# A change to a kernel

A Trainium2 kernel in raw Bass. Each change is traced through the code before it is run; then its result is given, and at the end why.

## The kernel

This version passes the check below. Parts that the changes do not touch are left out, as marked.

~~~python
from contextlib import ExitStack
import concourse.bass as bass
from concourse import mybir
F32 = mybir.dt.float32
BF16 = mybir.dt.bfloat16
I32 = mybir.dt.int32
ALU = mybir.AluOpType
ACT = mybir.ActivationFunctionType
AX_X = mybir.AxisListType.X
P = 128
EPS = 1e-5
TINY = 1e-20
TILES = 4
GROUP = TILES * P
U = 4
KEEP = 3
WIN = 64
BEYOND = 64
WIDE = 256
EARLY = 3
QUAD = 32
ROWS0 = 2
ROWS1 = 20
PAIRS1 = 16
NODEQ = 2
def node_tiles(i):
    return 2 if ROWS0 <= i < PAIRS1 else 1 if ROWS0 <= i < ROWS1 else 0
def gnn_kernel(nc, E, x, xt, src, src_rows, dst, dst_rows, ea, W1, b1, g1, be1, W2, b2, g2, be2, Wl, bl, out):
    N, F = x.shape
    NI, FE = ea.shape[0], ea.shape[1] // 2
    H2 = W2.shape[1] // P
    NT = 25
    PN = N // NT
    NG = NI * U
    assert F == P and FE * 2 == P and NT * PN == N and H2 == 2
    assert (NG - 1) * GROUP < E <= NG * GROUP
    YROWS = 25 * P
    NB = (N + WIDE) // WIDE
    NAGG = NB * WIDE
    assert NAGG >= N + WIN and NI % 2 == 0
    CH = 4 * PN
    CHUNKS = [(c, min(CH, N - c)) for c in range(0, N, CH)]
    NC = len(CHUNKS)
    DVE_MEAN = 2
    DVE_RELU = 4
    DVE_NORM = [0, 0, 0, 0, 2, 2, 1]
    BATCH = [(t, min(4, NT - t)) for t in range(0, NT, 4)]
    XLOADS = [BATCH[0:1], BATCH[1:2], BATCH[2:4], BATCH[4:]]
    YSAVES = [BATCH[0:2], BATCH[2:4], BATCH[4:6], BATCH[6:]]
    ytab = nc.dram_tensor("ytab", (YROWS, F), F32, kind="Internal").ap()
    h2x_dram = nc.dram_tensor("h2x_dram", (P, H2, N), F32, kind="Internal").ap()
    spill = nc.dram_tensor("spill", (NI, P, TILES * F), F32, kind="Internal").ap()
    rc_dram = nc.dram_tensor("rc_dram", (N,), F32, kind="Internal").ap()
    hot_dram = nc.dram_tensor("hot_dram", (NI, P, U * TILES * WIN), BF16, kind="Internal").ap()
    ctx = ExitStack()
    with ctx:
        def sb(name, shape, dt=F32):
            return ctx.enter_context(nc.sbuf_tensor(name, shape, dt))
        def pb(name, shape):
            return ctx.enter_context(nc.psum_tensor(name, shape, F32))
        def sem(name):
            return ctx.enter_context(nc.semaphore(name))
        GF = TILES * F
        res = sb("res", [P, NI * KEEP * GF])
        work = sb("work", [P, 6, GF])
        away = [work[:, 0, :], work[:, 1, :]]
        folded = [work[:, 3, 2 * F:3 * F], work[:, 3, 3 * F:4 * F]]
        gdiag = work[:, 3, 3 * F:4 * F]
        mx = work[:, 0:4, :]
        onesf = work[:, 3, F:2 * F]
        back = work[:, 4, :]
        work2 = sb("work2", [P, 4, TILES * WIN])
        eat = [work2[:, :, :].rearrange("p q e -> p (q e)"), work[:, 4:6, :].rearrange("p a f -> p (a f)")]
# ... lines 74 to 77 left out
        hotb2 = work[:, 5, :].bitcast(BF16).rearrange("p (q w) -> p q w", q=U)
        agg = sb("agg", [P, NAGG])
        cnt = sb("cnt", [P, NAGG])
        srci = sb("srci", [P, TILES, NG], I32)
# ... lines 82 to 96 left out
        RCN = NI // 2 - 5
        XTP = NT // RCN
        RCP = 5
        RCW = N // RCP
        CUTS = [(0, PN // 16 * 16), (PN // 16 * 16, PN)]
        NODEIN = 16 * ((H2 + len(CUTS)) * (RCN + 1) + 3 + 3 * H2)
        TAB = 16 * (len(CUTS) * len(YSAVES) + 1)
# ... lines 104 to 106 left out
        giota = hotb[:, :, :].rearrange("p q w -> p (q w)").bitcast(F32)
        at = NI * KEEP * GF
        def tail(n):
            nonlocal at
            at -= n
            return res[:, at:at + n]
        ysb = tail(NT * F)
        NODES = range(ROWS0, ROWS1)
        NODEAT = [P * sum(node_tiles(m) for m in range(i)) for i in range(ROWS1 + 1)]
        srcz = tail(NODEAT[-1] // 2).bitcast(BF16)
        TAB0 = at
        xt0 = tail(N)
        XT0 = at
        dsti = tail(TILES * NG)
        drow = tail(GROUP)
# ... lines 122 to 129 left out
        near = 0
        def head(n):
            nonlocal near
            near += n
            return res[:, near - n:near]
        h2 = head(H2 * N)
        xn = head(NT * F)
        w2 = head(H2 * P)
        wl = head(H2 * F)
        blr = head(F)
        zo = head(NT * F)
        h2r = head(H2 * N)
        z = head(NT * F)
        bs2 = head(NC * 6)
        sm2 = head(2 * NC)
        junk = head(4 * CH)
        bs3 = head(NT * 6)
        mv3 = head(NT * 2)
        rs3 = head(NT)
        nm3 = head(NT)
        colh = head(16)
        mv2 = head(2 * H2)
        assert H2 * N + NT * F + (H2 + H2 + 1) * P <= 9 * KEEP * GF and near <= (NI - 3) * KEEP * GF
        XP = 20
        XW = XP * NT
        XSTEPS = [(h, k, min(XP, PN - k)) for k in range(0, PN, XP) for h in range(H2)]
        w2x = agg[:, 0:H2 * P]
        h2x = agg[:, 3 * GF:3 * GF + XW]
        xgt = [agg[:, (1 + k) * GF:(2 + k) * GF] for k in range(2)]
        sq = [agg[:, (4 + k) * GF:(5 + k) * GF] for k in range(2)]
        assert XW <= 512 and len(XSTEPS) <= XT0 // (KEEP * GF) - 1
        psT = [pb(f"psT{i}", [P, 512]) for i in range(2)]
        psH = [pb(f"psH{i}", [P, GF]) for i in range(2)]
        psC = [pb(f"psC{i}", [P, GF]) for i in range(2)]
        psS = pb("psS", [P, 512])
        psX = pb("psX", [P, 512])
        psA = [psH[0], psH[1], psC[0], psC[1]]
        psP = [psH[0], psH[1], psT[0], psC[1]]
        gram = psT[0][:, F:2 * F]
        iotap = psC[0][:, U * WIN:(U + 1) * WIN]
        nodep = psC[0][0:PN, (U + 1) * WIN:(U + 1) * WIN + NT]
        NODECUT = [(t, t + 5) for t in range(0, NT, 5)]
        NB5 = len(NODECUT)
        NODEROWS = 12
        srcn = res[:, NODEROWS * KEEP * GF:NODEROWS * KEEP * GF + NODEAT[-1]]
        LONE = TAB0 - NT * P
        lone_hot = res[:, LONE:TAB0]
        pair_hot = res[:, LONE - 2 * NT * P:LONE]
        assert LONE - 2 * NT * P >= PAIRS1 * KEEP * GF and LONE >= ROWS1 * KEEP * GF
        assert NODEROWS * KEEP * GF + NODEAT[-1] <= PAIRS1 * KEEP * GF
        def node_chunk(i, b):
            t0, t1 = NODECUT[b]
            w = node_tiles(i) * P
            return (pair_hot if i < PAIRS1 else lone_hot)[0:PN, t0 * w:t1 * w]
        PRODUCTS = [(0, q) for q in range(U)] + [(1, 0)]
        for i in range(1, NI):
            order = [(i, 1), (i, 2), (i, 3)] + ([(i + 1, 0)] if i + 1 < NI else [])
            PRODUCTS += order if i not in NODES else order[1:] + order[:1]
        def products_through(i, q):
            return PRODUCTS.index((i, q)) + 1
        negu = psX[:, 0:F].unsqueeze(1).broadcast_to([P, TILES, F])
        COLS = [(k, min(512, NAGG - k)) for k in range(0, NAGG, 512)]
        psK = [psT[1], psC[0], psH[0]]
        assert NG <= P and WIN * U <= 512
        BANK = [psT[0], psT[1], psS] + psA
        s_x = [sem(f"x_loaded{k}") for k in range(len(XLOADS))]
        s_w1x = sem("w1x_loaded")
        s_w = sem("w_loaded")
        s_rows = sem("dst_loaded")
        s_src = sem("src_loaded")
        s_node = sem("node_numbers_ready")
        s_srcb = sem("src_rows_spread")
        s_srcz = sem("src_rows_less_partition")
        consts_kept = sem("constants_in_psum")
        nhot_ready = sem("node_onehots_ready")
        nhot_used = sem("node_onehots_used")
        rows_kept = sem("node_rows_turned_copied")
        rows_added = sem("node_rows_added")
        s_cols = sem("cols_loaded")
        s_ident = sem("ident_ready")
        s_pool = sem("pool_chain")
        s_wsgn = sem("w1_signed")
        s_dv = sem("dve_chain")
        s_rowf = sem("rows_as_float")
        s_rowt = sem("rows_turned")
        s_idx = sem("indices_ready")
        s_wide = sem("widest_window_ready")
        s_yps = sem("y_psum")
        s_ysb = sem("y_ready")
        s_zr = sem("zeros_ready")
        s_tab = sem("table_written")
        x_ps = sem("w2_x_psum")
        x_out = sem("w2_x_copied")
        x_saved = sem("w2_x_saved")
        ea_loaded = [sem(f"ea_loaded{i}") for i in range(2)]
        prod_ready = sem("ea_product_ready")
        gathered = [[sem(f"gathered{p}_{i}") for i in range(U)] for p in range(2)]
        x_gathered = [sem(f"x_rows_gathered{i}") for i in range(EARLY)]
        xg_turned = sem("x_rows_turned")
# ... lines 229 to 295 left out
        def c(i, n=1):
            return col[:, i:i + n]
        def resg(i, q):
            return res[:, bass.ds((i * KEEP + q) * GF, GF)]
        def slot(i, par, q):
            return resg(i, q) if q < KEEP else away[par]
        def tiles(g):
            return g.rearrange("p (j f) -> p j f", j=TILES)
        def first(i, q, back_by):
            return isinstance(i, int) and U * i + q < back_by
        def normalise(act, b, zv, zov):
            t0, n = BATCH[b]
            act.wait_ge(s_ln, b + 1)
            for t in range(t0, t0 + n - DVE_NORM[b]):
                act.activation(zov[:, t, :], zv[:, t, :], ACT.Identity, bias=nm3[0:PN, t:t + 1],
                               scale=rs3[0:PN, t:t + 1]).then_inc(s_zo, 1)
        def counts_out(q):
            q.dma_start(cntc[0:PN, :], cnt[0:1, 0:N]).then_inc(s_cc, 16)
        def counts_to_dram(q):
            q.wait_ge(s_rc, 2)
            q.dma_start(rc_dram.rearrange("(p t) -> p t", t=NT), cntc[0:PN, :]).then_inc(s_rcd, 16)
        def counts_back(q, k):
            if k == 0:
                q.wait_ge(s_rcd, 16)
                q.wait_ge(agg_set, 2)
            cut = slice(k * RCW, (k + 1) * RCW)
            q.dma_start(cnt[:, cut], rc_dram[cut].partition_broadcast(P)).then_inc(s_rcb, 16)
        def invert_counts(dve):
            dve.wait_ge(s_cc, 16)
            dve.tensor_scalar(cntc[0:PN, :], cntc[0:PN, :], 1.0, None, ALU.max).then_inc(s_rc, 1)
            dve.wait_ge(s_rc, 1)
            dve.reciprocal(cntc[0:PN, :], cntc[0:PN, :]).then_inc(s_rc, 1)
        def general(dve, resg):
            iota0, now = giota[:, 0:WIDE], giota[:, WIDE:2 * WIDE]
            dve.tensor_copy(work[0:1, 2, 0:NG], basei[0:1, :]).then_inc(g_base, 1)
            dve.wait_ge(agg_set, 2)
            dve.memset(agg[:, :], 0.0)
            dve.memset(cnt[:, :], 0.0)
            dve.wait_ge(hot_back[0], 16)
# ... lines 335 to 339 left out
            with dve.Fori(0, NI) as i:
                for q in range(U):
                    g = U * i + q
                    if q == KEEP:
                        dve.wait_ge(g_back, 16 * (i + 1))
                    dve.tensor_tensor(tiles(mx[:, 0, :]), tiles(resg(i, q) if q < KEEP else back), negu, ALU.max
                                      ).then_inc(g_m, 1)
                    dve.wait_ge(g_iota, (NB + 1) * g + 1)
                    dve.tensor_copy(now, iota0).then_inc(g_iota, 1)
                    with dve.Fori(0, NB) as b:
# ... lines 350 to 356 left out
                        dve.wait_ge(g_summed, NB * g + b + 1)
                        a = agg[:, bass.ds(b * WIDE, WIDE)]
                        n = cnt[:, bass.ds(b * WIDE, WIDE)]
                        dve.tensor_tensor(a, a, psH[0][:, 0:WIDE], ALU.add)
                        dve.tensor_tensor(n, n, psH[1][:, 0:WIDE], ALU.add).then_inc(g_added, 1)
                        dve.wait_ge(g_added, NB * g + b + 1)
            none = res[:, NI * KEEP * GF - NAGG:NI * KEEP * GF]
            dve.tensor_scalar(none, cnt[:, :], 0.0, None, ALU.is_equal).then_inc(g_added, 1)
            dve.wait_ge(g_added, NB * NG + 1)
            dve.sem_inc(s_masked, 1)
            dve.tensor_scalar(none, none, c(C_U), -1.0, ALU.mult, ALU.mult).then_inc(g_added, 1)
            dve.wait_ge(g_added, NB * NG + 2)
            dve.tensor_tensor(agg[:, :], agg[:, :], none, ALU.add)
            invert_counts(dve)
            dve.drain().then_inc(sums_over, 1)
        block = ctx.enter_context(nc.Block())
        @block.sync
        def _(sp):
# ... lines 375 to 388 left out
            def load_ea(i, par):
                if not first(i, 0, 2 * U):
                    sp.wait_ge(prod_ready, max(products_through(i - 2, q) for q in range(U)))
                sp.dma_start(eat[par], ea[bass.ds(i, 1), :, :].rearrange("i p e -> (i p) e")).then_inc(ea_loaded[par], 16)
            def spill_out(i, par):
                sp.wait_ge(h_ready, U * i + U)
                sp.dma_start(spill[bass.ds(i, 1), :, :].rearrange("a p f -> (a p) f"), away[par]).then_inc(spilled[par], 16)
# ... lines 396 to 405 left out
            for k, v in enumerate((g2, be2, b2)):
                for h in range(H2):
                    sp.dma_start(k2[:, 2 * k + h:2 * k + h + 1],
                                 v[h * P:(h + 1) * P].rearrange("(p a) -> p a", a=1)).then_inc(s_nodein, 16)
# ... lines 410 to 419 left out
            def load_hot(i, par):
                sp.dma_start((hotb, hotb2)[par][:, :, :].rearrange("p q w -> p (q w)"),
                             hot_dram[bass.ds(i, 1), :, :].rearrange("a p w -> (a p) w")
                             ).then_inc(hot_back[par], 16)
            def load_back(i):
                sp.wait_ge(m_ready, U * i + 1)
                sp.sem_inc(slot_passed, 1)
                sp.wait_ge(reload, 16 * (i + 1))
                sp.sem_inc(slot_passed, 1)
                sp.dma_start(resg(i, 0), spill[bass.ds(i + 1, 1), :, :].rearrange("a p f -> (a p) f")
                             ).then_inc(reload, 16)
            h2v = h2.rearrange("p (h t c) -> p h t c", h=H2, t=NT)
            xnv2 = xn[0:PN, :].rearrange("p (t f) -> p t f", t=NT)
            def load_nodes(k, half):
                for h in range(H2 if half == 0 else 0):
                    sp.dma_start(h2v[:, h, bass.ds(k * XTP, XTP), :],
                                 h2x_dram[:, h, bass.ds(k * XTP * PN, XTP * PN)].rearrange("p (t c) -> p t c", c=PN)
                                 ).then_inc(s_nodein, 16)
                if half == 1:
                    for a, b in CUTS:
                        sp.dma_start(xnv2[a:b, bass.ds(k * XTP, XTP), :],
                                     x[bass.ds(k * XTP * PN, XTP * PN), :].rearrange("(t p) f -> p t f", p=PN)[a:b]
                                     ).then_inc(s_nodein, 16)
            def load_rest():
                for h in range(H2):
                    sp.dma_start(h2v[:, h, RCN * XTP:NT, :],
                                 h2x_dram[:, h, RCN * XTP * PN:N].rearrange("p (t c) -> p t c", c=PN)
                                 ).then_inc(s_nodein, 16)
                for a, b in CUTS:
                    sp.dma_start(xnv2[a:b, RCN * XTP:NT, :],
                                 x[RCN * XTP * PN:N, :].rearrange("(t p) f -> p t f", p=PN)[a:b]).then_inc(s_nodein, 16)
            def load_weights():
                sp.dma_start(w2, W2[F:2 * F, :]).then_inc(s_nodein, 16)
                sp.dma_start(wl.rearrange("p (k c) -> p k c", k=H2), Wl.rearrange("(k p) c -> p k c", k=H2)
                             ).then_inc(s_nodein, 16)
                sp.dma_start(blr[0:PN, :], bl.partition_broadcast(PN)).then_inc(s_nodein, 16)
# ... lines 456 to 460 left out
            sp.wait_ge(prod_ready, NG)
            sp.dma_start(back, spill[0, :, :]).then_inc(reload, 16)
            load_hot(1, 1)
            spill_out(NI - 1, 1)
# ... lines 465 to 468 left out
                def load_step(i, par):
                    sp.wait_ge(hotf_ready, U * (i - 1))
                    sp.sem_inc(slot_passed, 1)
                    load_hot(i, par)
                    load_back(i - 1)
# ... lines 474 to 486 left out
            with sp.Else():
                sp.wait_ge(reload, 16)
                sp.dma_start(back, spill[0, :, :]).then_inc(g_back, 16)
                with sp.Fori(1, NI) as i:
                    sp.wait_ge(g_m, U * i)
                    sp.sem_inc(slot_passed, 1)
                    sp.dma_start(back, spill[bass.ds(i, 1), :, :].rearrange("a p f -> (a p) f")
                                 ).then_inc(g_back, 16)
                sp.wait_ge(g_m, NG)
# ... lines 496 to 502 left out
                        load_nodes(k, half)
                load_weights()
                load_rest()
            ov = out.rearrange("(t p) f -> p t f", p=PN)
            zov = zo[0:PN, :].rearrange("p (t f) -> p t f", t=NT)
            for b, (t, n) in enumerate(BATCH):
                by_dve = sum(DVE_NORM[:b + 1])
                sp.wait_ge(s_zo, t + n - by_dve)
                if by_dve:
                    sp.wait_ge(s_zod, by_dve)
                for c0, c1 in CUTS:
                    sp.dma_start(ov[c0:c1, t:t + n, :], zov[c0:c1, t:t + n, :]).then_inc(s_out, 16)
            sp.wait_ge(s_out, 16 * len(CUTS) * len(BATCH))
        @block.gpsimd
        def _(pool):
            pool.memset(ident[:, :], 0.0).then_inc(s_pool, 1)
            pool.wait_ge(s_pool, 1)
            pool.affine_select(out=ident[:, :], in_=ident[:, :], compare_op=ALU.not_equal, fill=1.0, base=0,
                               pattern=[[-1, P]], channel_multiplier=1).then_inc(s_ident, 1)
            pool.memset(zeros, 0.0).then_inc(s_zr, 1)
            pool.iota(iota[:, :], [[1, WIN]], base=0, channel_multiplier=0,
                      allow_small_or_imprecise_dtypes=True)
            pool.iota(nodeid, [[1, NT]], base=0, channel_multiplier=NT,
                      allow_small_or_imprecise_dtypes=True).then_inc(s_node, 1)
            pool.memset(onesb[:, :], 1.0)
            pool.memset(onesf, 1.0).then_inc(s_onesf, 1)
            pool.memset(ones[:, :], 1.0)
            pool.memset(epsc[:, :], EPS)
            pool.drain().then_inc(s_set, 1)
            def gather_x(q):
                rows = slot(0, 0, q)
                for j in range(TILES):
                    pool.indirect_dma_start(
                        rows[:, j * F:(j + 1) * F], None, x,
                        bass.IndirectOffsetOnAxis(ap=srci[:, j, q:q + 1], axis=0)
                    ).then_inc(x_gathered[q], 16)
            def gather(i, q):
                g = U * i + q
                if g >= U:
                    pool.wait_ge(h_ready, g - 3)
                if i >= 2 and q == KEEP:
                    pool.wait_ge(spilled[i % 2], 16 * (i // 2))
                if (i + 1) * KEEP * GF > XT0 and q == 0:
                    pool.wait_ge(x_ps, len(XSTEPS))
                if (i + 1) * KEEP * GF > TAB0 and q == 0:
                    pool.wait_ge(nhot_used, NB5 * len(NODES))
                rows = res[:, (i * KEEP + q) * GF:(i * KEEP + q + 1) * GF] if q < KEEP else away[i % 2]
                for j in range(node_tiles(i) if q == NODEQ else 0, TILES):
                    pool.indirect_dma_start(
                        rows[:, j * F:(j + 1) * F], None, ytab,
                        bass.IndirectOffsetOnAxis(ap=srci[:, j, g:g + 1], axis=0)
                    ).then_inc(gathered[i % 2][q], 16)
            pool.wait_ge(s_src, 16)
            for q in range(EARLY):
                if q == EARLY - 1:
                    pool.wait_ge(s_yps, len(BATCH))
                gather_x(q)
            pool.wait_ge(s_tab, TAB)
            pool.wait_ge(s_idx, 1)
            for i in range(NI):
                for q in range(EARLY if i == 0 else 0, U):
                    gather(i, q)
            def add_window(i, q):
                g = U * i + q
                base = nc.values_load(basei[0:1, bass.ds(g, 1)], engines=(mybir.EngineType.Pool,), min_val=0,
                                      max_val=N, skip_runtime_bounds_check_because="dst holds node numbers")
                pool.wait_ge(wsum_ready, g + 1)
                if not first(i, q, 1):
                    pool.wait_ge(agg_added, g)
                w = agg[:, bass.ds(base, WIN)]
                pool.tensor_tensor(w, w, wsum[:, q, :], ALU.add).then_inc(agg_added, 1)
            pool.wait_ge(s_wide, 1)
            wide = pool.value_load(rowi[0:1, 0:1], min_val=0, max_val=N)
            with pool.If(wide < WIN):
                pool.wait_ge(agg_set, 3)
                for i in range(2):
                    for q in range(U):
                        add_window(i, q)
                with pool.Fori(1, NI // 2) as k:
                    for i in (2 * k, 2 * k + 1):
                        for q in range(U):
                            add_window(i, q)
                pool.wait_ge(agg_added, NG)
                pool.sem_inc(sums_over, 1)
            pool.wait_ge(sums_over, 1)
            pool.wait_ge(s_rcb, 16 * RCP)
            for c0, cw in CHUNKS[DVE_MEAN:]:
                pool.tensor_tensor(agg[:, c0:c0 + cw], agg[:, c0:c0 + cw], cnt[:, c0:c0 + cw], ALU.mult
                                   ).then_inc(s_meanp, 1)
        @block.tensor
        def _(pe):
            pe.wait_ge(s_ident, 1)
            def spread_bases():
                pe.wait_ge(s_rowf, 2)
                pe.matmul(psT[0][:, 0:NG], drowb[0:NG, :], ident[0:NG, 0:NG], start=True, stop=True)
                pe.transpose(psT[1][0:1, 0:NG], rowst[0:NG, 2:3], ident[0:NG, 0:NG]).then_inc(s_rowt, 1)
            xtv = xt0.rearrange("f (t p) -> f t p", t=NT)
            LISTS = len(BATCH) - 1
# ... lines 601 to 615 left out
            def product(i, par, nth, q):
                g = U * i + q
                if q == 0:
                    pe.wait_ge(ea_loaded[par], 16 * nth)
                pe.wait_ge(h_ready, g - U + 1)
                more = q == NODEQ and i in NODES
                for b in range(2):
                    last = pe.matmul(psP[q][:, b * 2 * F:(b + 1) * 2 * F], ea_cols(par, q, b),
                                     w1e[:, :, :].rearrange("p a f -> p (a f)"), start=(b == 0 or not more),
                                     stop=not more)
                last.then_inc(prod_ready, 1)
            def node_rows(i):
                w = node_tiles(i) * P
                pe.wait_ge(h_ready, U * (i - 1) + 2)
                for b, (t0, t1) in enumerate(NODECUT):
                    pe.wait_ge(nhot_ready, NB5 * (i - ROWS0) + b + 1)
                    for t in range(t0, t1):
                        k = (t - t0) * w
                        last = pe.matmul(psP[1][:, 0:w], ysb[0:PN, t * F:(t + 1) * F], node_chunk(i, b)[:, k:k + w],
                                         start=(t == 0), stop=(t == NT - 1))
                    last.then_inc(nhot_used, 1)
            def rows_back(i):
                pe.wait_ge(rows_kept, i - ROWS0 + 1)
                for j in range(node_tiles(i)):
                    last = pe.matmul(psP[NODEQ][:, j * F:(j + 1) * F], rowst_sb[:, j * P:(j + 1) * P], ident[:, :],
                                     start=False, stop=(j == node_tiles(i) - 1))
                last.then_inc(rows_added, 1)
            def ea_cols(par, q, b):
                at = (q * 2 + b) * P
                return eat[par][:, at:at + P]
            def turn_first(q):
                if q < EARLY:
                    pe.wait_ge(x_gathered[q], 64)
                    if q >= 2:
                        pe.wait_ge(xg_copied, q - 1)
                    for j in range(TILES):
                        last = pe.transpose(psC[q % 2][:, j * P:(j + 1) * P], slot(0, 0, q)[:, j * F:(j + 1) * F],
                                            ident[:, :])
                    last.then_inc(xg_turned, 1)
            def product_first(q):
# ... lines 656 to 660 left out
                for b in range(2):
                    last = pe.matmul(psP[q][:, b * 2 * F:(b + 1) * 2 * F], ea_cols(0, q, b),
                                     w1e[:, :, :].rearrange("p a f -> p (a f)"), start=(b == 0), stop=(q >= EARLY and b == 1))
                if q < EARLY:
                    pe.wait_ge(xg_copied, q + 1)
# ... lines 666 to 669 left out
            def counts(i, par):
                pe.wait_ge(hotb_ready, i + 1)
                if i:
                    pe.wait_ge(cnt_placed, i)
                    pe.wait_ge(x_out, min(i, len(XSTEPS)))
                for j in range(TILES):
                    last = pe.matmul(psT[1][:, 0:U * WIN].rearrange("p (q w) -> p q w", q=U), onesb[:, :],
                                     hot[par][:, :, j * WIN:(j + 1) * WIN], start=(j == 0), stop=(j == TILES - 1))
                last.then_inc(cnt_ps, 1)
            def x_product(m):
                h, k, n = XSTEPS[m]
                pe.wait_ge(cnt_placed, m + 1)
                pe.matmul(psT[1][:, 0:n * NT].rearrange("o (p t) -> o p t", t=NT), w2x[:, h * P:(h + 1) * P],
                          xtv[:, :, k:k + n].rearrange("f t p -> f p t"), start=True, stop=True).then_inc(x_ps, 1)
            def edge_step(i, par, nth):
                if i in NODES:
                    node_rows(i)
                else:
                    product(i, par, nth, 1)
                if i <= len(XSTEPS):
# ... lines 690 to 694 left out
                counts(i, par)
                if i in NODES:
                    pe.wait_ge(rows_kept, i - ROWS0 + 1)
                    product(i, par, nth, 1)
                    rows_back(i)
# ... lines 700 to 717 left out
            def stay_awake(n):
                for _ in range(n):
                    pe.matmul(psH[1][:, 0:P], ident[:, :], ident[:, :], start=True, stop=True)
# ... lines 721 to 736 left out
            def window_sum(i, q):
                g = U * i + q
                pe.wait_ge(m_ready, g + 1)
                pe.wait_ge(hotf_ready, g + 1)
                if not first(i, q, 4):
                    pe.wait_ge(wsum_ready, g - 3)
                for j in range(TILES):
                    n = min(WIN + BEYOND, (TILES - j) * WIN)
                    last = pe.matmul(psA[q][:, 0:n], mx[:, q, j * F:(j + 1) * F], hotf[:, q, j * WIN:j * WIN + n],
                                     start=(j == 0), stop=(j == TILES - 1))
                last.then_inc(summed, 1)
# ... lines 748 to 769 left out
            pe.wait_ge(s_w2s, 1)
            for h in range(H2):
                last = pe.matmul(psX[:, 2 * F + h:2 * F + h + 1], w2[:, h * P:(h + 1) * P], c(C_U), start=True,
                                 stop=True)
            last.then_inc(s_w2s, 1)
            prods = [(n, h) for n in range(NC) for h in range(H2)]
            for k, (n, h) in enumerate(prods):
                c0, cw = CHUNKS[n]
                if n < DVE_MEAN:
                    pe.wait_ge(s_mean, n + 1)
                else:
                    pe.wait_ge(s_meanp, n + 1 - DVE_MEAN)
                if k >= len(BANK):
                    pe.wait_ge(s_h2, k - len(BANK) + 1)
                pe.matmul(BANK[k % len(BANK)][:, 0:cw], w2[:, h * P:(h + 1) * P], agg[:, c0:c0 + cw], start=True,
                          stop=True).then_inc(s_h2ps, 1)
            def bias(b):
                for t in range(BATCH[b][1]):
                    pe.matmul(BANK[b][0:PN, t * F:(t + 1) * F], ident[0:PN, 0:PN], blr[0:PN, :], start=(t == 0),
                              stop=False)
            pe.wait_ge(s_h2, len(prods))
            pe.wait_ge(s_nodein, NODEIN)
            for b in range(4):
                bias(b)
            assert len(BATCH) <= len(BANK)
            for b, (t0, n) in enumerate(BATCH):
                pe.wait_ge(s_h2r, b + 1 if b < DVE_RELU else H2 * (b + 1) - DVE_RELU)
                pe.wait_ge(s_h2rd, min(b + 1, DVE_RELU))
                for t in range(n):
                    o = BANK[b][0:PN, t * F:(t + 1) * F]
                    for h in range(H2):
                        n0 = h * N + (t0 + t) * PN
                        last = pe.matmul(o, h2r[:, n0:n0 + PN], wl[:, h * F:(h + 1) * F], start=False,
                                         stop=(t == n - 1 and h == H2 - 1))
                last.then_inc(s_ops, 1)
                if 1 <= b < len(BATCH) - 3:
                    bias(b + 3)
        @block.scalar
        def _(act):
# ... lines 809 to 816 left out
            def x_rows_out(q):
                act.wait_ge(xg_turned, q + 1)
                if q >= 2:
                    act.wait_ge(prod_ready, q - 1)
                act.activation(xgt[q % 2], psC[q % 2][:, :], ACT.Copy).then_inc(xg_copied, 1)
            def squares(i, q):
                g = U * i + q
                act.wait_ge(h_ready, g + 1)
                act.activation(sq[g % 2], slot(i, i % 2, q), ACT.Square).then_inc(sq_ready, 1)
            def hot_out(i, par):
                act.wait_ge(hotb_ready, i + 1)
                act.dma_start(hot_dram[bass.ds(i, 1), :, :].rearrange("a p w -> (a p) w"),
                              hot[par][:, :, :].rearrange("p q w -> p (q w)")).then_inc(hot_saved[par], 16)
            def x_product_out(m):
                h, k, n = XSTEPS[m]
                act.wait_ge(x_ps, m + 1)
                if m:
                    act.wait_ge(x_saved, 16 * m)
                act.activation(h2x[:, 0:n * NT], psT[1][:, 0:n * NT], ACT.Copy).then_inc(x_out, 1)
                act.wait_ge(x_out, m + 1)
                act.dma_start(h2x_dram[:, h, k * NT:(k + n) * NT], h2x[:, 0:n * NT]).then_inc(x_saved, 16)
            def place_counts(i):
                bases = [nc.values_load(basei[0:1, bass.ds(U * i + q, 1)], engines=(mybir.EngineType.Activation,),
                                        min_val=0, max_val=N,
                                        skip_runtime_bounds_check_because="dst holds node numbers") for q in range(U)]
                act.wait_ge(cnt_ps, i + 1)
                if i:
                    act.wait_ge(cnt_placed, i)
                for q in range(U):
                    r = QUAD * q
                    last = act.activation(cnt[r:r + 1, bass.ds(bases[q], WIN)],
                                          psT[1][r:r + 1, q * WIN:(q + 1) * WIN], ACT.Copy)
                last.then_inc(cnt_placed, 1)
            def whole_counts(n):
                c0, cw = COLS[n]
                act.wait_ge(cnt_summed, n + 1)
                act.activation(cnt[:, c0:c0 + cw], psK[n % len(psK)][:, 0:cw], ACT.Copy).then_inc(cnt_whole, 1)
# ... lines 854 to 866 left out
            def rows_out(i):
                w = node_tiles(i) * P
                act.wait_ge(nhot_used, NB5 * (i - ROWS0 + 1))
                act.activation(rowst_sb[:, 0:w], psP[1][:, 0:w], ACT.Copy).then_inc(rows_kept, 1)
            for i in range(1, NI - 1):
                if i in NODES:
                    rows_out(i)
                if i <= len(XSTEPS):
# ... lines 875 to 890 left out
            def mark_edgeless(half):
                if half == 0:
                    act.wait_ge(cnt_whole, len(COLS))
                    act.wait_ge(x_saved, 16 * len(XSTEPS))
                else:
                    act.wait_ge(sq_summed, 2)
                cut = slice(half * NAGG // 2, (half + 1) * NAGG // 2)
                act.activation(agg[:, cut], cnt[:, cut], ACT.Relu, bias=ones[:, :], scale=-1.0).then_inc(agg_set, 1)
            mark_edgeless(0)
            mark_edgeless(1)
# ... lines 901 to 905 left out
            def hot_rows(i, q, par, uses):
                g = U * i + q
                if q == 0:
                    act.wait_ge(hot_back[par], 16 * uses)
                if not first(i, q, 4):
                    act.wait_ge(summed, g - 3)
                act.activation(hotf[:, q, :], (hotb, hotb2)[par][:, q, :], ACT.Copy).then_inc(hotf_ready, 1)
            def window_out(i, q):
                g = U * i + q
                act.wait_ge(summed, g + 1)
                if not first(i, q, 4):
                    act.wait_ge(agg_added, g - 3)
                act.activation(wsum[:, q, :], psA[q][:, 0:WIN], ACT.Copy).then_inc(wsum_ready, 1)
            def spread_step(i, par, uses):
                for q in range(U):
                    hot_rows(i, q, par, uses)
                    if q >= 2:
                        window_out(i, q - 2)
                    elif not (isinstance(i, int) and i == 0):
                        window_out(i - 1, q + 2)
            act.wait_ge(prod_ready, NG)
# ... lines 927 to 934 left out
            for n, (c0, cw) in enumerate(CHUNKS):
                act.wait_ge(s_h2, H2 * (n + 1))
                hc = h2[:, N + c0:N + c0 + cw]
                if n >= 2:
# ... lines 939 to 949 left out
            def relu(n):
                c0, cw = CHUNKS[n]
                for h in range(H2 if n >= DVE_RELU else 1):
                    act.activation(h2r[:, h * N + c0:h * N + c0 + cw], h2[:, h * N + c0:h * N + c0 + cw], ACT.Relu,
                                   bias=colh[:, 12 + h:13 + h], scale=colh[:, 10 + h:11 + h]).then_inc(s_h2r, 1)
# ... lines 955 to 964 left out
        def _(dve):
            chain = [0]
            def link(ins):
                chain[0] += 1
                ins.then_inc(s_dv, 1)
                dve.wait_ge(s_dv, chain[0])
# ... lines 971 to 996 left out
            dve.wait_ge(s_rowt, 1)
            link(dve.tensor_tensor(loc[:, :, :], loc[:, :, :], psT[0][:, 0:NG].unsqueeze(1).broadcast_to([P, TILES, NG]),
                                   ALU.subtract))
            link(dve.tensor_reduce(rowc[0:1, 0:1], psT[1][0:1, 0:NG], AX_X, ALU.max))
            dve.tensor_copy(lows, psT[0][0:1, 0:NG])
            link(dve.tensor_copy(basei[0:1, :], psT[0][0:1, 0:NG]))
            link(dve.tensor_tensor(highs, psT[1][0:1, 0:NG], lows, ALU.add))
            dve.memset(col[:, C_M:C_M + 1], 0.0).then_inc(s_idx, 1)
            link(dve.tensor_tensor(highs[:, 0:NG - U], highs[:, 0:NG - U], lows[:, U:NG], ALU.subtract))
            link(dve.tensor_reduce(rowc[0:1, 1:2], highs[:, 0:NG - U], AX_X, ALU.max))
            link(dve.tensor_scalar(rowc[0:1, 1:2], rowc[0:1, 1:2], float(WIN), rowc[0:1, 0:1], ALU.add, ALU.max))
            dve.tensor_copy(rowi[0:1, 0:1], rowc[0:1, 1:2]).then_inc(s_wide, 1)
            def onehots(i):
                if i >= 2:
                    dve.wait_ge(hot_saved[i % 2], 16 * (i // 2))
                    dve.wait_ge(cnt_ps, i - 1)
                columns = iota[:, :] if i < 2 else iotap
                dve.tensor_tensor(hot[i % 2][:, :, :].rearrange("p q (j w) -> p q j w", j=TILES),
                                  columns.unsqueeze(1).unsqueeze(1).broadcast_to([P, U, TILES, WIN]),
                                  loc[:, :, U * i:U * (i + 1)].rearrange("p j q -> p q j").unsqueeze(3).broadcast_to(
                                      [P, U, TILES, WIN]), ALU.is_equal).then_inc(hotb_ready, 1)
            def make_h(i, par, nth, q):
                g = U * i + q
                dve.wait_ge(prod_ready, products_through(i, q))
                if i == 0 and q < EARLY:
                    dve.tensor_copy(slot(i, par, q), psP[q][:, :]).then_inc(h_ready, 1)
                    return
                tables = [m for m in range(par, i + 1, 2) if m or q >= EARLY]
                dve.wait_ge(gathered[par][q], sum(16 * (TILES - (node_tiles(m) if q == NODEQ else 0)) for m in tables))
                h = slot(i, par, q)
                if q == NODEQ and i in NODES:
                    w = node_tiles(i) * F
                    dve.wait_ge(rows_added, i - ROWS0 + 1)
                    dve.tensor_tensor(h[:, w:GF], psP[q][:, w:GF], h[:, w:GF], ALU.add)
                    dve.tensor_copy(h[:, 0:w], psP[q][:, 0:w]).then_inc(h_ready, 1)
                    return
                dve.tensor_tensor(h, psP[q][:, :], h, ALU.add).then_inc(h_ready, 1)
            def node_onehots(i, batches):
                if i not in NODES:
                    return
                w = node_tiles(i) * P
                if i == PAIRS1 and batches[0] == 0:
                    dve.wait_ge(x_ps, len(XSTEPS))
                for b in batches:
                    t0, t1 = NODECUT[b]
                    if i not in (ROWS0, PAIRS1):
                        dve.wait_ge(nhot_used, NB5 * (i - 1 - ROWS0) + b + 1)
                    dve.tensor_tensor(node_chunk(i, b).rearrange("p (t e) -> p t e", t=t1 - t0),
                                      srcz[0:PN, NODEAT[i]:NODEAT[i] + w].unsqueeze(1).broadcast_to([PN, t1 - t0, w]),
                                      nodep[:, t0:t1].unsqueeze(2).broadcast_to([PN, t1 - t0, w]), ALU.is_equal
                                      ).then_inc(nhot_ready, 1)
            def sum_h(i, par, q):
                dve.wait_ge(h_ready, U * i + q + 1)
                last = dve.tensor_tensor(psS[:, :], slot(i, par, q), psS[:, :], ALU.add)
                if i == NI - 1:
                    last.then_inc(h_summed, 1)
            def sum_sq(g):
                dve.wait_ge(sq_ready, g + 1)
                last = dve.tensor_tensor(psX[:, :], sq[g % 2], psX[:, :], ALU.add)
                if g >= NG - 3:
                    last.then_inc(sq_summed, 1)
            def fold(k, ps):
                dve.tensor_reduce(folded[k], ps[:, :].rearrange("p (j f) -> p f j", j=TILES), AX_X, ALU.add
                                  ).then_inc(s_folded, 1)
            def edge_step(i, par, nth):
                for q in range(U):
                    make_h(i, par, nth, q)
                    sum_h(i, par, q)
                    if U * i + q:
                        sum_sq(U * i + q - 1)
                    if q == 0:
                        if i == 1:
                            keep_in_psum()
                            node_onehots(ROWS0, (0, 1, 2))
                        node_onehots(i + 1, (3, 4))
                    if q == 1:
                        onehots(i + 1)
                    if q == 2 and i:
                        node_onehots(i + 2, (0,))
                    if q == 3 and i:
                        node_onehots(i + 2, (1, 2))
            def keep_in_psum():
                dve.wait_ge(xg_copied, EARLY)
                dve.wait_ge(s_node, 1)
                dve.tensor_copy(iotap, iota[:, :])
                dve.tensor_scalar(nodep, nodeid[0:PN, :], nodeid[0:PN, 0:1], -1.0, ALU.subtract, ALU.mult
                                  ).then_inc(consts_kept, 1)
                dve.wait_ge(consts_kept, 1)
                dve.wait_ge(s_srcz, 1)
            def last_step(i, par, nth):
                for q in range(U - 1):
                    make_h(i, par, nth, q)
                    sum_h(i, par, q)
                    sum_sq(U * i + q - 1)
                dve.wait_ge(h_summed, U - 1)
                fold(0, psS)
                dve.wait_ge(sq_summed, 1)
                sum_sq(NG - 2)
                dve.wait_ge(sq_summed, 2)
                fold(1, psX)
                make_h(i, par, nth, U - 1)
            dve.wait_ge(s_set, 1)
            dve.wait_ge(s_idx, 1)
            onehots(0)
            for i in range(NI - 1):
                edge_step(i, i % 2, i // 2 + 1)
            last_step(NI - 1, 1, NI // 2)
            def bn(ins):
                bnc[0] += 1
                ins.then_inc(s_bn1, 1)
                dve.wait_ge(s_bn1, bnc[0])
            bnc = [0]
            dve.wait_ge(s_wide, 1)
            wide = dve.value_load(rowi[0:1, 0:1], min_val=0, max_val=N)
            dve.wait_ge(s_folded, 3)
            bn(dve.scalar_tensor_tensor(out=gdiag, in0=gram, scalar=1.0 / E, in1=ident[:, :], op0=ALU.mult,
                                        op1=ALU.mult))
            dve.tensor_scalar(c(C_M), psT[0][:, 0:1], 1.0 / E, None, ALU.mult)
            bn(dve.tensor_reduce(c(C_Q), gdiag, AX_X, ALU.add))
            bn(dve.scalar_tensor_tensor(out=c(C_Q), in0=psT[0][:, 1:2], scalar=1.0 / E, in1=c(C_Q), op0=ALU.mult,
                                        op1=ALU.add))
            bn(dve.scalar_tensor_tensor(out=c(C_V), in0=c(C_M), scalar=c(C_M), in1=c(C_Q), op0=ALU.mult,
                                        op1=ALU.subtract))
            bn(dve.tensor_scalar(c(C_V), c(C_V), -1.0, 0.0, ALU.mult, ALU.max))
            bn(dve.tensor_tensor(c(C_M), c(C_M), c(C_B1), ALU.add))
            bn(dve.tensor_tensor(c(C_M), c(C_B1), c(C_M), ALU.subtract))
# ... lines 1123 to 1132 left out
            def maxes(i, q):
                g = U * i + q
                if not first(i, q, 4):
                    dve.wait_ge(summed, g - 3)
                if q < KEEP:
                    hin = resg(i, q)
                else:
                    dve.wait_ge(reload, 16 * (i + 1))
                    hin = back if isinstance(i, int) and i == 0 else resg(i - 1, 0)
                dve.tensor_tensor(tiles(mx[:, q, :]), tiles(hin), negu, ALU.max).then_inc(m_ready, 1)
            def sum_step(i):
                for q in range(U):
                    maxes(i, q)
            with dve.If(wide < WIN):
                sum_step(0)
                dve.wait_ge(agg_set, 2)
                dve.tensor_scalar(agg[:, :], agg[:, :], c(C_U), -1.0, ALU.mult, ALU.mult).then_inc(agg_set, 1)
                sum_step(1)
                invert_counts(dve)
# ... lines 1152 to 1159 left out
            for c0, cw in CHUNKS[:DVE_MEAN]:
                dve.tensor_tensor(agg[:, c0:c0 + cw], agg[:, c0:c0 + cw], cnt[:, c0:c0 + cw], ALU.mult
                                  ).then_inc(s_mean, 1)
            bsv = bs2.rearrange("p (n s) -> p n s", s=6)
            for n, (c0, cw) in enumerate(CHUNKS):
                for h in range(H2):
                    k = H2 * n + h
                    dve.wait_ge(s_h2ps, k + 1)
                    hc = h2[:, h * N + c0:h * N + c0 + cw]
                    dve.tensor_tensor(hc, BANK[k % len(BANK)][:, 0:cw], hc, ALU.add).then_inc(s_h2, 1)
                dve.wait_ge(s_h2, H2 * n + 1)
                dve.bn_stats(bsv[:, n, :], h2[:, c0:c0 + cw]).then_inc(s_h2st, 1)
            dve.wait_ge(s_w2s, 2)
            dve.tensor_tensor(k2[:, 4:6], k2[:, 4:6], psX[:, 2 * F:2 * F + H2], ALU.add)
            dve.wait_ge(s_h2st, NC)
            dve.bn_aggr(mv2[:, 0:2], bs2)
# ... lines 1176 to 1180 left out
            def b2n(ins):
                bn2[0] += 1
                ins.then_inc(s_bn2, 1)
                dve.wait_ge(s_bn2, bn2[0])
# ... lines 1185 to 1191 left out
            b2n(dve.tensor_tensor(colh[:, 10:12], colh[:, 10:12], k2[:, 0:2], ALU.mult))
            for h in range(H2):
                last = dve.scalar_tensor_tensor(out=colh[:, 12 + h:13 + h], in0=colh[:, 14 + h:15 + h],
                                                scalar=colh[:, 10 + h:11 + h], in1=k2[:, 2 + h:3 + h], op0=ALU.mult,
                                                op1=ALU.add)
            b2n(last)
            dve.wait_ge(s_h2, NC * H2)
            for k in range(DVE_RELU + 1):
                for part, n in ((0, k), (1, k - 1)):
                    if not 0 <= n < DVE_RELU:
                        continue
                    c0, cw = CHUNKS[n]
                    hc = h2[:, N + c0:N + c0 + cw]
                    if part == 0:
                        dve.tensor_scalar(hc, hc, colh[:, 11:12], colh[:, 13:14], ALU.mult, ALU.add
                                          ).then_inc(s_h2n, 1)
                    else:
                        dve.wait_ge(s_h2n, n + 1)
                        dve.tensor_scalar(h2r[:, N + c0:N + c0 + cw], hc, 0.0, None, ALU.max).then_inc(s_h2rd, 1)
# ... lines 1211 to 1213 left out
            def out_relu(b):
                t0, n = BATCH[b]
                dve.wait_ge(s_ops, b + 1)
                dve.scalar_tensor_tensor(out=z[0:PN, t0 * F:(t0 + n) * F], in0=BANK[b][0:PN, 0:n * F], scalar=0.0,
                                         in1=xn[0:PN, t0 * F:(t0 + n) * F], op0=ALU.max, op1=ALU.add).then_inc(s_z, 1)
            def row_stats(b):
                t0, n = BATCH[b]
                dve.wait_ge(s_z, b + 1)
                for t in range(t0, t0 + n):
                    ins = dve.bn_stats(b3[:, t, :], zv[:, t, :])
                ins.then_inc(s_rst, 1)
            def join_stats(b):
                t0, n = BATCH[b]
                dve.wait_ge(s_rst, b + 1)
                for t in range(t0, t0 + n):
                    ins = dve.bn_aggr(m3[:, t, :], b3[:, t, :])
                ins.then_inc(s_rag, 1)
            def rstd(b):
                t0, n = BATCH[b]
                dve.wait_ge(s_sqrt3, b + 1)
                dve.reciprocal(rs3[0:PN, t0:t0 + n], rs3[0:PN, t0:t0 + n]).then_inc(s_rs, 1)
            def shift(b):
                t0, n = BATCH[b]
                dve.wait_ge(s_rs, b + 1)
                dve.scalar_tensor_tensor(out=nm3[0:PN, t0:t0 + n], in0=m3[:, t0:t0 + n, 0], scalar=-1.0,
                                         in1=rs3[0:PN, t0:t0 + n], op0=ALU.mult, op1=ALU.mult).then_inc(s_ln, 1)
            zov = zo[0:PN, :].rearrange("p (t f) -> p t f", t=NT)
            def normalise_last(b):
                t0, n = BATCH[b]
                dve.wait_ge(s_ln, b + 1)
                for t in range(t0 + n - DVE_NORM[b], t0 + n):
                    dve.tensor_scalar(zov[:, t, :], zv[:, t, :], rs3[0:PN, t:t + 1], nm3[0:PN, t:t + 1], ALU.mult,
                                      ALU.add).then_inc(s_zod, 1)
            NBT = len(BATCH)
            for b in range(NBT + 2):
# ... lines 1249 to 1251 left out
                for step, batch in steps:
                    if 0 <= batch < NBT:
                        step(batch)
                if b >= 2 and DVE_NORM[b - 2]:
                    normalise_last(b - 2)
_INS = ['x', 'src', 'dst', 'edge_attr_64', 'L0_gnn_W1', 'L0_gnn_b1', 'L0_gnn_g1', 'L0_gnn_be1', 'L0_gnn_W2',
        'L0_gnn_b2', 'L0_gnn_g2', 'L0_gnn_be2', 'L0_gnn_Wl', 'L0_gnn_bl']
def kernel(**inputs):
# ... lines 1260 to 1266 left out
    N, F = x.shape
    E, FE = ea.shape
    NT = 25
    NG = -(-E // GROUP)
    def whole_groups(a, fill):
        return np.concatenate([a, np.full((NG * GROUP - E,) + a.shape[1:], fill, a.dtype)])
    src, dst, ea = whole_groups(src, N), whole_groups(dst, N), whole_groups(ea, 0)
    laid = {
# ... lines 1275 to 1277 left out
        'src_rows': np.concatenate([src.reshape(NG // U, U, P, TILES)[i, NODEQ, :, j]
                                    for i in range(ROWS0, ROWS1) for j in range(node_tiles(i))]),
        'dst': dst.reshape(NG, P, TILES).transpose(1, 2, 0),
        'dst_rows': dst.reshape(NG, GROUP),
        'edge_attr': ea.reshape(NG // U, U, P, 2, 2, FE).transpose(0, 4, 5, 1, 3, 2).reshape(NG // U, 2 * FE, U * 2 * P),
    }
    laid.update((name, given[name]) for name in _INS[4:])
    for name, a in laid.items():
        a = np.ascontiguousarray(a)
        arrays[f"in_{name}"] = a
        args.append(nc.dram_tensor(f"in_{name}", a.shape, mybir.dt.from_np(a.dtype), kind="ExternalInput").ap())
    shape = inputs['x'].shape
    args.append(nc.dram_tensor("out_dram", shape, F32, kind="ExternalOutput").ap())
    gnn_kernel(nc, E, *args)
    r = run(nc, [arrays], core_ids=[0])
    return r.results[0]["out_dram"]
~~~

## The check

Each version is built for the chip and then run in the instruction-level simulator with its race detector on. The run must end, and the outputs must be finite and agree with the reference within bounds. A version can fail by a data race, a semaphore race, a deadlock, NaN or inf, wrong values, a read of memory that it has not written, or a refusal by the build. The simulator fills memory that was never written with NaN and refuses most reads of bytes that still belong to an earlier tile.

## Change 1, to the kernel above

~~~diff
--- before.py
+++ after.py
@@ -20,11 +20,11 @@
 EARLY = 3
 QUAD = 32
 ROWS0 = 2
-ROWS1 = 20
+ROWS1 = 21
 PAIRS1 = 16
 NODEQ = 2
 def node_tiles(i):
-    return 2 if ROWS0 <= i < PAIRS1 else 1 if ROWS0 <= i < ROWS1 else 0
+    return 2 if ROWS0 <= i < ROWS1 else 0
 def gnn_kernel(nc, E, x, xt, src, src_rows, dst, dst_rows, ea, W1, b1, g1, be1, W2, b2, g2, be2, Wl, bl, out):
     N, F = x.shape
     NI, FE = ea.shape[0], ea.shape[1] // 2
@@ -172,15 +172,16 @@
         NB5 = len(NODECUT)
         NODEROWS = 12
         srcn = res[:, NODEROWS * KEEP * GF:NODEROWS * KEEP * GF + NODEAT[-1]]
-        LONE = TAB0 - NT * P
-        lone_hot = res[:, LONE:TAB0]
-        pair_hot = res[:, LONE - 2 * NT * P:LONE]
-        assert LONE - 2 * NT * P >= PAIRS1 * KEEP * GF and LONE >= ROWS1 * KEEP * GF
+        CHUNK = 10 * P
+        pair_hot = res[:, XT0 - NB5 * CHUNK:XT0]
+        RING = ((ROWS1 - 1) * KEEP + 1) * GF
+        ring_hot = [res[:, RING:RING + CHUNK], res[:, RING + CHUNK:RING + 2 * CHUNK], agg[:, H2 * P:H2 * P + CHUNK]]
+        assert XT0 - NB5 * CHUNK >= PAIRS1 * KEEP * GF and XT0 <= RING and RING + 2 * CHUNK <= TAB0
         assert NODEROWS * KEEP * GF + NODEAT[-1] <= PAIRS1 * KEEP * GF
         def node_chunk(i, b):
-            t0, t1 = NODECUT[b]
-            w = node_tiles(i) * P
-            return (pair_hot if i < PAIRS1 else lone_hot)[0:PN, t0 * w:t1 * w]
+            if i < PAIRS1:
+                return pair_hot[0:PN, b * CHUNK:(b + 1) * CHUNK]
+            return ring_hot[(NB5 * (i - PAIRS1) + b) % 3][0:PN, :]
         PRODUCTS = [(0, q) for q in range(U)] + [(1, 0)]
         for i in range(1, NI):
             order = [(i, 1), (i, 2), (i, 3)] + ([(i + 1, 0)] if i + 1 < NI else [])
@@ -545,6 +546,10 @@
                 if (i + 1) * KEEP * GF > XT0 and q == 0:
                     pool.wait_ge(x_ps, len(XSTEPS))
                 if (i + 1) * KEEP * GF > TAB0 and q == 0:
+                    pool.wait_ge(nhot_used, NB5 * len(NODES))
+                if (i, q) == (PAIRS1, 0):
+                    pool.wait_ge(nhot_used, NB5 * (PAIRS1 - 1 - ROWS0) + 1)
+                if (i, q) == (ROWS1 - 1, 1):
                     pool.wait_ge(nhot_used, NB5 * len(NODES))
                 rows = res[:, (i * KEEP + q) * GF:(i * KEEP + q + 1) * GF] if q < KEEP else away[i % 2]
                 for j in range(node_tiles(i) if q == NODEQ else 0, TILES):
@@ -1039,8 +1044,9 @@
                     dve.wait_ge(x_ps, len(XSTEPS))
                 for b in batches:
                     t0, t1 = NODECUT[b]
-                    if i not in (ROWS0, PAIRS1):
-                        dve.wait_ge(nhot_used, NB5 * (i - 1 - ROWS0) + b + 1)
+                    back = NB5 if i < PAIRS1 else 3
+                    if i != ROWS0 and (i, b // 3) != (PAIRS1, 0):
+                        dve.wait_ge(nhot_used, NB5 * (i - ROWS0) + b + 1 - back)
                     dve.tensor_tensor(node_chunk(i, b).rearrange("p (t e) -> p t e", t=t1 - t0),
                                       srcz[0:PN, NODEAT[i]:NODEAT[i] + w].unsqueeze(1).broadcast_to([PN, t1 - t0, w]),
                                       nodep[:, t0:t1].unsqueeze(2).broadcast_to([PN, t1 - t0, w]), ALU.is_equal
@@ -1068,13 +1074,16 @@
                         if i == 1:
                             keep_in_psum()
                             node_onehots(ROWS0, (0, 1, 2))
-                        node_onehots(i + 1, (3, 4))
+                        node_onehots(i + 1, (3, 4) if i + 1 < PAIRS1 else (1, 2))
                     if q == 1:
                         onehots(i + 1)
                     if q == 2 and i:
-                        node_onehots(i + 2, (0,))
+                        if i + 1 >= PAIRS1:
+                            node_onehots(i + 1, (3, 4))
+                        if i + 2 < PAIRS1:
+                            node_onehots(i + 2, (0,))
                     if q == 3 and i:
-                        node_onehots(i + 2, (1, 2))
+                        node_onehots(i + 2, (1, 2) if i + 2 < PAIRS1 else (0,))
             def keep_in_psum():
                 dve.wait_ge(xg_copied, EARLY)
                 dve.wait_ge(s_node, 1)
~~~

### Trace

1. The diff, hunk by hunk.
   - `ROWS1` 20→21, and `node_tiles` returns 2 for steps 2..20. Touches `NODES`, `NODEAT`, `srcz`, `TAB0`, `XT0`, gather counts, `PRODUCTS`.
   - `pair_hot` moves to end at `XT0`. `ring_hot` is new: two chunks in `res` from `RING`, one in `agg`.
   - Pool `gather`: `nhot_used` waits at (16,0) and (20,1). The row-22 wait stays.
   - `node_onehots`: the reuse distance is 3 for steps from 16 on.
   - DVE `edge_step`: new places for the batches of steps from 16 on.

2. Sizes. `RCN` and the old asserts (`LONE >= ROWS1 * KEEP * GF` with `TAB0 = NI*1536 - 5248`) need NI >= 26. For NI = 28, `res` alone is 43008 floats; with `agg` and `cnt` (at least 3072 each, as `sq` ends at 3072), `work` and `work2` it reaches 53248, all of the 208 KiB the Trainium skill (SBUF) gives, with other tensors still to come. So NI = 26. N is not printed. 3125 (PN 125) fits every assert and gives 14 `XSTEPS`; it is used below.

3. New layout. `NODEAT[-1]` = 19*256 = 4864, so `srcz` takes 2432. `TAB0` = 39936-3200-2432 = 34304; `XT0` = 31179. `pair_hot` = 24779..31179. `RING` = 61*512 = 31232; ring slots are 31232..32512, 32512..33792 and agg 256..1536. Asserts: 24779 >= 24576; 31179 <= 31232; 33792 <= 34304; 18432+4864 = 23296 <= 24576. All hold. `len(XSTEPS)` = 14 <= 19 holds. `res` does not grow.

4. Do the shifted tails collide? Relative to `XT0`, the old `pair_hot` covered -6475..-75 and the new one -6400..0. The only newly covered part is the last 75 floats of `dsti`, whose lower part the old chunk 4 already covered. `dsti` holds the raw dst numbers, while `onehots` reads `loc`. The conversion is left out (lines 971 to 996), but it precedes step 1 on DVE. `srcn` now reaches into row 15; `gather(12, 0)` waits `h_ready` 45, long after `keep_in_psum` waits `s_srcz` in step 1. The code that fills `srcz` and the rest of the tails are left out.

5. Ring slots 0 and 1 lie inside `xt0` (31179..34304), which PE reads in `x_product`. The first ring write is row 16, batch 0, in DVE step 14 at q = 3: `i == PAIRS1 and batches[0] == 0` waits `x_ps` 14. Batch (1,2) follows on DVE in step 15. All xt0 reads are finished.

6. Ring slot 2, agg 256..1536. Neighbours: `w2x` 0..256 and `h2x` from 1536 are disjoint, `sq` starts at 2048. `xgt` 512..1536 overlaps, but ACT writes it and PE reads it only for the first three products, and DVE passed `prod_ready` for those in step 0. Afterwards `mark_edgeless(0)` overwrites the slot on ACT. ACT has by then run `rows_out(20)`, which waits `nhot_used` 95. Ordered at both ends.

7. Ring reuse. Chunk number n = 5(i-16)+b uses slot n%3. Row 16: b = 0,1,2 skip the wait (first uses); b = 3 waits 70+4-3 = 71, which is row 16 chunk 0 used; b = 4 waits 72. Row 17: b = 0 waits 73 (row 16 chunk 2), matching n = 5 after n = 2. Row 20: b = 4 waits 90+5-3 = 92, row 20 chunk 1. Each count is exactly three chunks back. Row 15 keeps distance 5: 65+b+1-5, row 14's same chunk.

8. Are all chunks issued once, in `nhot_ready` order? Step 13: q2 (15,0), q3 (15,1,2). Step 14: q0 (15,3,4), q2 nothing, q3 (16,0). Step 15: q0 (16,1,2), q2 (16,3,4), q3 (17,0). Step 19: q0 (20,1,2), q2 (20,3,4), q3 asks for 21, which returns. Five per row, total 95. The counts agree with `NB5 * (i - ROWS0) + b + 1`.

9. Deadlock? DVE step 19, q = 2 waits `nhot_used` 91, so PE must have run `node_rows(20)` chunk 0 before DVE makes h(19,3). `node_rows(20)` waits `h_ready` 78, given by h(19,1), and `nhot_ready` 91, given in step 18 q3. PE must first leave step 19. DVE has already made h(19,2), which waited `rows_added` for 19, so node_rows, counts(19), product(19,1) and rows_back(19) are all finished. Only lines 700 to 717 stand between; whether they wait for h(19,3) is not printed. The printed DVE code takes sums itself through `sum_h` and `sum_sq`, and `node_rows` carries its own wait on h(i-1,1), so no printed line needs such a wait.

10. DVE step 19, q = 0 for b = 2 waits 90, the last chunk of `node_rows(19)`. Its chunks 3 and 4 were issued in step 18 q2. DVE step 18, q = 3 for row 20 batch 0 waits 88, row 19 chunk 2, whose one-hots came at step 18 q0. No cycle.

11. Pool against `pair_hot`. `gather(16, 0)` writes 24576..25088, in chunk 0 (24779..26059), and waits 5*13+1 = 66, row 15 chunk 0 used. Does q = 2 reach chunk 1? It gathers 25856..26112, and chunk 1 starts at 26059, so 66 is not enough by itself. Its `h_ready` wait is 66-3 = 63, which is h(15,2). That followed `rows_added` for 15, after all of `node_rows(15)`. TensorE completes matmuls in program order by the Trainium skill (TensorE), so chunk 1 is free. Rows 17..19 come later still.

12. Pool against the ring. `gather(20, 0)` writes 30720..31232, ending exactly at `RING`; its overlap with xt0 is covered by the `x_ps` wait (32256 > 31179). q = 1 starts in slot 0 and waits 95. Can that be met? It needs PE step 20 and DVE step 19 q2; those need gathers of row 19, all issued earlier on Pool. Yes. Row 21 (32256..33792) comes behind it. Row 22 (33792..35328) passes `TAB0` and waits 95 before touching `srcz`.

13. Gather counts: Pool loops from `node_tiles(i)` and `make_h` sums `TILES - node_tiles(m)`, the same function. h(20,2) columns 0..256 are written by DVE after `rows_added` 19, so no byte is left stale. The host builds `src_rows` from the same ranges, and `srcz` is read up to 4864, its length.

14. Step 20 turned into a node step: PE ends with (20,1), then (21,1) opens step 21, which matches `PRODUCTS`. product(21,1) waits `h_ready` 82, h(20,1), so psH[1] is free. ACT's `rows_out(20)` and `rows_back(20)` follow the same `NODES` test. Two-tile widths of `rowst_sb` and psH[1] were already used for rows 2..15.

15. Operands: the one-hot compare reads `srcz` in SBUF and `nodep` in PSUM, one PSUM tensor input, and writes SBUF from partition 0. Legal on VectorE. Every ring slice is [PN, 1280] with w = 256 and five tiles, equal to the view.

16. Weighing. No printed line yields a race, cycle or stale value. The riskiest new accesses are gather(16,2) into chunk 1, closed by `h_ready` 63 through `rows_added`, and the DVE wait on `node_rows(20)` in step 19, closed on the printed lines by rows_back(19) preceding h(19,2). Residual risk lies in the left-out tails, the `srcz` fill and lines 700 to 717. The forecast is a pass.

Verdict before the run: it passes the check (chance of passing: 85 in 100).

### Result

The version passed the check.

## Why change 1 passed

A near version failed with a data race:

~~~text
RaceCondition: Single-core race (core 0)
WRITE(res) without proper synchronization with prior op READ(res) which is PE instruction #599, but this WRITE is only synchronized with PE instructions through #598. The current op is SDMA packets on SWDGE queue 0 (qPoolDynamic) engines 0,1,2,3,4,5,6,7,8,9,10,11,12,13,14,15 (#229 on engine 0).
Prior Instruction I-2917 :  PE Matmult wait:S[node_onehots_ready]>=66 out=[dt.float32@psH1_set:[[512, 128], [1, 256]]] in=[dt.float32@res_set+24779:[[39936, 125], [1, 256]], dt.float32@res_set+36736:[[39936, 125], [1, 128]]] start_tensor_calc=True stop_tensor_calc=False tile_size=(128, 128) tile_position=(0, 0) 
[cut]
~~~

From that version to this one:

~~~diff
--- before.py
+++ after.py
@@ -548,4 +548,6 @@
                 if (i + 1) * KEEP * GF > TAB0 and q == 0:
                     pool.wait_ge(nhot_used, NB5 * len(NODES))
+                if (i, q) == (PAIRS1, 0):
+                    pool.wait_ge(nhot_used, NB5 * (PAIRS1 - 1 - ROWS0) + 1)
                 if (i, q) == (ROWS1 - 1, 1):
                     pool.wait_ge(nhot_used, NB5 * len(NODES))
~~~

The weak place is Pool's first gather into `pair_hot`. The new `pair_hot = res[:, XT0 - NB5 * CHUNK:XT0]` starts at 24779. `gather(16, 0)` writes 24576..25088, and its j = 1 part, 24704..24832, already reaches chunk 0. Its own `pool.wait_ge(h_ready, g - 3)` asks for 61, which is h(15,0). `PRODUCTS` puts (15, 0) before (14, 1), and so before `node_rows(15)`, which PE may start at `h_ready` 58; 61 therefore orders nothing against that read.

The added `pool.wait_ge(nhot_used, NB5 * (PAIRS1 - 1 - ROWS0) + 1)` asks for 66: row 15, chunk 0 used.

The near version lacks only this wait. Its message names the PE matmul that waits `node_onehots_ready` >= 66 and reads `res_set+24779`, against an SWDGE write on the Pool queue. The gather number is not printed, but `gather(16, 0)` follows from the addresses.

In the kernel before the change `pair_hot` started at 25088, exactly where `gather(16, 0)` ends. `gather(16, 1)` waits `h_ready` 62, h(15,1), whose product PE issues after `node_rows(15)`. That also covers chunk 1 here.

The deciding rule comes from code and message: a write over bytes PE reads needs a wait that implies that read. A chip run is not run.

The trace in hindsight. The forecast was right. Step 11 decided it: `gather(16, 0)` against chunk 0, closed by `nhot_used` 66, the wait whose removal the near version tests. 

Step 11 tested q = 2 with `h_ready` 63; q = 1 writes 25088..25600 and its 62 already follows `node_rows(15)`. Step 16 ranked `gather(16, 2)` as riskiest, though the near run broke at offset 24779, in the range of `gather(16, 0)`.

The message's row length 39936 and its 125 partitions confirm step 2's NI = 26 and PN = 125. Steps 4 and 9 rested on left-out lines (the `dsti` and `srcz` fill, and 700 to 717); the pass settles those doubts for the simulator.

To carry over. When a buffer that shares memory with later gathers is moved down, recompute the first gather that now touches it, and check that the count it waits for implies the last read of that chunk; a wait that sufficed for the next gather may be one step too late for this one.
